# A change to a kernel

A Trainium2 kernel in raw Bass. Each change is traced through the code before it is run; then its result is given, and at the end why.

## The inputs

From the reference program:

~~~python
kernel_name = 'mk_prb_d1_jaxref_r8_5cb91b'
~~~

The reference program's inputs, by name, type and shape:

~~~text
L0_attn_x: float32 [16, 256, 128]
L0_attn_Wq: float32 [128, 128]
L0_attn_bq: float32 [128]
L0_attn_Wk: float32 [128, 128]
L0_attn_bk: float32 [128]
L0_attn_Wv: float32 [128, 128]
L0_attn_bv: float32 [128]
L0_attn_Wo: float32 [128, 128]
L0_attn_bo: float32 [128]
L0_attn_rel_k: float32 [257, 8]
L0_attn_rel_v: float32 [257, 8]
L0_ffn_W1: float32 [512, 128]
L0_ffn_b1: float32 [512]
L0_ffn_W2: float32 [128, 512]
L0_ffn_b2: float32 [128]
~~~

## The kernel

This version passes the check below. Parts that the changes do not touch are left out, as marked.

~~~python
import math
from contextlib import ExitStack
import numpy as np
import concourse.bass as bass
from concourse import mybir
F32 = mybir.dt.float32
F16 = mybir.dt.float16
BF16 = mybir.dt.bfloat16
U32 = mybir.dt.uint32
ALU = mybir.AluOpType
ACT = mybir.ActivationFunctionType
X_AXIS = mybir.AxisListType.X
B, S, D = 16, 256, 128
# ... lines 14 to 17 left out
FF = 4 * D
P = 128
TOK = B * S
KH = S // P
FT = FF // P
# ... lines 23 to 25 left out
QN = 32
# ... lines 27 to 30 left out
COLS = H * QN
CH = 4
NCH = TOK // (CH * P)
# ... lines 34 to 46 left out
def wait(eng, sem, value):
    if isinstance(value, int) and value <= 0:
        return
    eng.wait_ge(sem, value)
def layer_kernel(nc, x, wqT, bq, wkT, bk, wvT, bv, woT, bo, rel_kT, rel_v, w1T, b1, w2T, b2, out):
    ctx = ExitStack()
    with ctx:
        def sb(name, shape, dt):
            return ctx.enter_context(nc.sbuf_tensor(name, shape, dt))
        def sem(name):
            return ctx.enter_context(nc.semaphore(name))
        q_dram = nc.dram_tensor("q_dram", (2, D, TOK), F16, kind="Internal").ap()
        qr_dram = nc.dram_tensor("qr_dram", (2, D, TOK), F16, kind="Internal").ap()
# ... lines 60 to 62 left out
        identf = sb("identf", [P, P], F32)
        identb = sb("identb", [P, P], BF16)
        negid = sb("negid", [P, P], BF16)
        hmask = sb("hmask", [P, HH], F32)
        kst = sb("kst", [KR, G, TOK], F16)
        e4 = sb("e4", [KR, EW], F16)
        qbd = sb("qbd", [KR, 2, G, HH, 8 * QN], F16)
        qrel = sb("qrel", [KR, H, J, 8 * Q0], F16)
        by_q_room = sb("by_q_room", [P, 4 * Q0 * H * J * 2], F16)
        qrel_by_q = by_q_room[0:KR, :].rearrange("p (x q m y) -> p x q m y", x=4, q=Q0, y=2)
        v_sb = sb("v_sb", [P, TOK // P, G, VC], F16)
        gv = sb("gv", [P, NU, RC], F16)
        attT = sb("attT", [P, B, S], F32)
        xr = sb("xr", [P, BG, S, HD], F32)
        big = sb("big", [P, 2 * 8 * KH * COLS], F32)
        probs = big[:, :].bitcast(F16).rearrange("p (s x k b c) -> p s x k b c", s=2, x=2, b=8, k=KH)
        at = [0]
        def carve(shape, dt=F32):
            n = int(np.prod(shape)) * (2 if dt == F16 else 4) // 4
# ... lines 82 to 84 left out
            if dt == F16:
                v = v.bitcast(F16)
            if len(shape) == 1:
                return v
            names = " ".join("abcd"[:len(shape)])
            return v.rearrange(f"p ({names}) -> p {names}", **{c: n for c, n in zip("abcd", shape)})
        x_sb = carve([TOK // P, D])
        xn = carve([2, CH, D])
        xT = carve([2, CH * P])
        hid = carve([2, FT, CH * P], F16)
        q_hi, q_lo = carve([TOK], F16), carve([TOK], F16)
        k_hi, k_lo = carve([TOK], F16), carve([TOK], F16)
        p32 = sb("p32", [P, 2, KH, COLS], F32)
        p32_flat = p32[:, :, :, :].rearrange("p s k c -> p (s k c)")
        w1_sb = p32_flat[:, 0:2 * FF].rearrange("p (w n) -> p w n", w=2)
        eraw = p32_flat[0:KR, 2 * FF:2 * FF + EW]
        gvraw = attT[:, :, :].rearrange("p b s -> p (b s)")[:, 0:NU * HD].rearrange("p (u d) -> p u d", d=HD)
        xr_flat = xr[:, :, :, :].rearrange("p b s d -> p (b s d)")
        place = [0]
        def in_xr(n, dt=F32):
            words = n * (2 if dt == F16 else 4) // 4
            piece = xr_flat[:, place[0]:place[0] + words]
            place[0] += words
            return piece.bitcast(F16) if dt == F16 else piece
# ... lines 109 to 115 stand in the diff
        wo_sb = in_xr(D)
        wv_by_d = in_xr(D)
        place[0] = 0
# ... lines 119 to 125 stand in the diff
        wthr = sb("wthr", [P, 4], F32)
        wneg_flat = attT[:, :, :].rearrange("p b s -> p (b s)")[:, NU * HD:NU * HD + 2 * FF]
        wneg = wneg_flat.rearrange("p (w n) -> p w n", w=2)
        q_rooms = (by_q_room[:, 0:4 * FF], wneg_flat.bitcast(F16), p32_flat[:, 0:2 * FF].bitcast(F16))
        q_nat = [q_rooms[r].rearrange("p (s n b q) -> p s n b q", s=2, n=NQB, b=4) for r in (0, 1, 2, 1)]
        vare = sb("vare", [P, 2, CH], F32)
        rstd = sb("rstd", [P, 2, CH], F32)
        shift = sb("shift", [P, 2, CH], F32)
        neghalf = sb("neghalf", [P, 2 * CH], F32)
        s0 = sb("s0", [P, COLS], BF16)
        mx = sb("mx", [P, COLS], BF16)
        mcol = sb("mcol", [P, 2, G], BF16)
        own = sb("own", [P, 2, D], F32)
        obd_flat = own[:, :, :].rearrange("p s n -> p (s n)")
        stats = obd_flat[:, 0:2 * CH * 6].rearrange("p (s t n) -> p s t n", s=2, t=CH)
        mv = obd_flat[:, 2 * CH * 6:2 * CH * 9].rearrange("p (s t n) -> p s t n", s=2, t=CH)
        ps_s = ctx.enter_context(nc.psum_tensor("ps_s", [P, 2, KH, COLS], F32))
        ps_t = ctx.enter_context(nc.psum_tensor("ps_t", [P, 512], F32))
        ps_o = ctx.enter_context(nc.psum_tensor("ps_o", [P, 512], F32))
        ps_r = ctx.enter_context(nc.psum_tensor("ps_r", [P, 512], F32))
        ps_y = ctx.enter_context(nc.psum_tensor("ps_y", [P, 512], F32))
        q_out = [sem(f"q_out{i}") for i in range(BG)]
        nat_out = [sem(f"nat_out{i}") for i in range(2)]
# ... lines 149 to 170 left out
def stack_keys(eng, v, i, signal):
    cols = bass.ds(i * (2 * CH * P), 2 * CH * P)
# ... lines 173 to 175 left out
def save_rest(eng, v, i, signal):
    own = bass.ds(i * (2 * CH), 2 * CH)
# ... lines 178 to 187 left out
def down_part(nc, v, bank, fs, hid_used):
    for f in fs:
        for t in range(CH):
            for x in range(2):
                ins = nc.tensor.matmul(bank[:, P * t:P * t + P], v["hid"][:, x, f, P * t:P * t + P],
                                       v["w16"][:, 1, P * f:P * f + P], start=(f == 0 and x == 0 and t == 0),
                                       stop=False, skip_group_check=True)
        if hid_used is not None:
            ins.then_inc(hid_used, 1)
def add_bias(nc, v, bank, which):
    return nc.tensor.matmul(bank.rearrange("p (t n) -> p t n", t=CH), v["pick"][0:64, :],
                            v["bhl"][0:64, which, :].rearrange("p (o n) -> p o n", o=1).to_broadcast([64, CH, D]),
                            start=False, stop=True, skip_group_check=True)
def key_low(nc, v, c):
    own = slice(CH * P * c, CH * P * c + CH * P)
    return nc.vector.scalar_tensor_tensor(out=v["k_lo"][:, own], in0=v["ps_r"][:, :], scalar=v["bcol"][:, 1:2],
                                          in1=v["k_hi"][:, own], op0=ALU.add, op1=ALU.subtract)
def value_parts(v, c):
    own = v["v_sb"][:, CH * c:CH * c + CH, :, :]
    return v["ps_y"][:, :].rearrange("p (t g e) -> p t g e", t=CH, g=G), own[:, :, :, 0:VD], own[:, :, :, VD:VC]
def pair_words(v, x, q, n):
    src = v["qrel"][:, :, :, :].rearrange("p h j c -> p (h j c)").bitcast(U32).rearrange("p (m x q) -> p x q m", m=H * J, x=4)
    dst = v["by_q_room"][0:KR, :].bitcast(U32).rearrange("p (x q m) -> p x q m", x=4, q=Q0)
    return src[:, x, q:q + n, :], dst[:, x, q:q + n, :]
def half_pair(nc, v, x, half):
    src, dst = pair_words(v, x, Q0 // 2 * half, Q0 // 2)
    nc.gpsimd.tensor_copy(dst, src).then_inc(v["by_q_ready"], 1)
def build_first(nc, v):
# ... lines 216 to 222 stand in the diff
    wqkv, bvb, bobb, bo2b, onesf, bcol = v["wqkv"], v["bvb"], v["bobb"], v["bo2b"], v["onesf"], v["bcol"]
    wthr, wneg = v["wthr"], v["wneg"]
    w1_sb, wabs, wdiv, rcol = v["w1_sb"], v["wabs"], v["wdiv"], v["rcol"]
    stats, mv, vare, rstd, shift, neghalf = v["stats"], v["mv"], v["vare"], v["rstd"], v["shift"], v["neghalf"]
# ... lines 227 to 232 stand in the diff
    with ctx:
        def sem(name):
            return ctx.enter_context(nc.semaphore(name))
        w_in, b_in, row_in, ff_in, pad_in = sem("w_in"), sem("b_in"), sem("row_in"), sem("ff_in"), sem("pad_in")
        x_in = [sem(f"x_in{i}") for i in range(4)]
        relv_out, gv_in, pads_ready, e_in = sem("relv_out"), sem("gv_in"), sem("pads_ready"), sem("e_in")
        ones_ready, ident_ready, zero_ready = sem("ones_ready"), sem("ident_ready"), sem("zero_ready")
        dve_step, zero_q = sem("dve_step"), sem("zero_q")
        wabs_ready, gamma_ready = sem("wabs_ready"), sem("gamma_ready")
        w1_ready, w2_ready, wv_ready = sem("w1_ready"), sem("w2_ready"), sem("wv_ready")
        var_ready, power_ready, rstd_ready, xn_ready = sem("var_ready"), sem("power_ready"), sem("rstd_ready"), sem("xn_ready")
        xnT_ready, xT_ready = sem("xnT_ready"), sem("xT_ready")
# ... lines 245 to 252 stand in the diff
        x_t = x.rearrange("b (h p) d -> p (b h) d", p=P)
        def tiles(c, n=CH):
            return slice(c * n, c * n + n)
        def third(j):
            return slice(NU // 3 * j, NU // 3 * j + NU // 3)
        def natural(t):
            return t.rearrange("p (b n q) -> p n b q", b=2, q=QN)
        def group_of(c):
            return [g for g, members in enumerate(GROUPS) if c in members][0]
        @block.sync
        def _(sp):
            half = TOK // P // 2
            sp.dma_start(x_sb[:, 0:CH, :], x_t[:, 0:CH, :]).then_inc(x_in[0], 16)
            sp.dma_start(wqkv[:, 0, :], v["wqT"]).then_inc(w_in, 16)
# ... lines 267 to 276 stand in the diff
            sp.dma_start(x_sb[:, half:, :], x_t[:, half:, :]).then_inc(x_in[3], 16)
            sp.dma_start(relv_dram[0:PAD, :], v["rel_v"][0:1, :].to_broadcast([PAD, HD])).then_inc(relv_out, 16)
            sp.dma_start(relv_dram[PAD:PAD + NREL, :], v["rel_v"][:, :]).then_inc(relv_out, 16)
            sp.dma_start(relv_dram[PAD + NREL:2 * S, :],
                         v["rel_v"][NREL - 1:NREL, :].to_broadcast([2 * S - PAD - NREL, HD])).then_inc(relv_out, 16)
            sp.wait_ge(relv_out, 48)
            win = bass.AP(tensor=relv_dram.tensor, offset=0, ap=[[HD, P], [1, NU * HD]])
            sp.dma_start(gvraw.rearrange("p u d -> p (u d)"), win).then_inc(gv_in, 16)
            sp.wait_ge(pads_ready, 2)
            for s in range(PARTS):
                for j in range(J):
                    r0, c0 = 32 * s + HD * j, PAD - (J - 1) + j
                    sp.dma_start(eraw[r0:r0 + HD, c0:c0 + NREL], v["rel_kT"]).then_inc(e_in, 16)
            def queries(i):
                sp.wait_ge(nat_hi_ready, 2 * i + 2)
                sp.wait_ge(nat_lo_ready, 2 * i + 2)
                save_natural(sp, v, i)
            def keys(i):
                sp.wait_ge(klo_ready, 2 * i + 2)
                stack_keys(sp, v, i, kst_in)
            def rest(i):
                sp.wait_ge(y_ready, 2 * i + 2)
# ... lines 299 to 310 left out
            sp.wait_ge(nat_out[0], 32)
            sp.wait_ge(nat_out[1], 32)
            load_queries(sp, v, 0, 0)
            rest(1)
            queries(2)
            keys(2)
            rest(2)
            sp.wait_ge(qhi_ready, NCH)
            save_queries(sp, v, 1, 0)
        @block.scalar
        def _(act):
            act.dma_start(w1_sb[:, 0, :], v["w1T"]).then_inc(ff_in, 16)
            act.dma_start(w1_sb[:, 1, :].rearrange("p (t n) -> p t n", t=FT),
                          v["w2T"].rearrange("(t p) n -> p t n", p=P)).then_inc(ff_in, 16)
            with nc.allow_non_contiguous_dma(reason="end rows of rel_k"):
                for end in range(2):
                    src = bass.AP(tensor=v["rel_kT"].tensor, offset=end * (NREL - 1), ap=[[0, KR // HD], [NREL, HD], [1, 1]])
                    act.dma_start(rcol[:, end:end + 1], src).then_inc(pad_in, 16)
            def copy_xT(c):
                act.wait_ge(xnT_ready, c + 1)
                wait(act, v_ready, c - 1)
                nc.scalar.activation(xT[:, c % 2, :], ps_t[:, :], ACT.Copy).then_inc(xT_ready, 1)
# ... lines 333 to 343 stand in the diff
                    act.wait_ge(w1_ready, 1)
                    act.wait_ge(w2_ready, 1)
                if c == 6:
                    act.wait_ge(nat_out[1], 32)
                    act.wait_ge(qhi_ready, 4)
                    act.wait_ge(qlo_ready, 4)
                nc.scalar.activation(q_nat[c // 2][:, 0, :, 2 * (c % 2):2 * (c % 2) + 2, :], natural(ps_o[:, :]),
                                     ACT.Identity, bias=bcol[:, 0:1]).then_inc(nat_hi_ready, 1)
            def normalize(c):
                act.wait_ge(rstd_ready, group_of(c) + 1)
                wait(act, xnT_ready, c - 1)
                for t in range(CH):
                    last = nc.scalar.activation(xn[:, c % 2, t, :], x_sb[:, c * CH + t, :], ACT.Identity,
                                                bias=shift[:, c % 2, t:t + 1], scale=rstd[:, c % 2, t:t + 1])
                last.then_inc(xn_ready, 1)
            act.wait_ge(x_in[0], 16)
            normalize(0)
            act.wait_ge(w_in, 48)
# ... lines 362 to 368 stand in the diff
                        if c + 1 == first:
                            act.wait_ge(x_in[i], 16)
                    normalize(c + 1)
                query_high(c)
                for f in range(FT):
                    hidden(c, f)
                act.wait_ge(k_ready, c + 1)
                nc.scalar.activation(k_hi[:, tiles(c, CH * P)], ps_r[:, :], ACT.Identity,
# ... lines 377 to 382 stand in the diff
                if c in GV_CHUNKS:
                    j = GV_CHUNKS.index(c)
                    act.wait_ge(gv_in, 16)
                    nc.scalar.activation(gv[:, third(j), 0:HD], gvraw[:, third(j), :], ACT.Copy).then_inc(gv_hi_ready, 1)
            act.wait_ge(qlo_ready, NCH)
            save_queries(act, v, 1, 1)
        @block.gpsimd
        def _(pool):
            nc.gpsimd.memset(identf[:, :], 0.0).then_inc(zero_ready, 1)
            nc.gpsimd.memset(onesf, 1.0).then_inc(ones_ready, 1)
            nc.gpsimd.memset(neghalf[:, :], -0.5).then_inc(ones_ready, 1)
# ... lines 394 to 400 stand in the diff
                own = slice(members[0] % 2, members[0] % 2 + len(members))
                nc.gpsimd.tensor_tensor(rstd[:, own, :].rearrange("p a t -> p (a t)"),
                                        vare[:, own, :].rearrange("p a t -> p (a t)"),
                                        neghalf[:, 0:CH * len(members)], ALU.pow).then_inc(power_ready, 1)
                pool.wait_ge(power_ready, g + 1)
                nc.gpsimd.tensor_tensor(shift[:, own, :].rearrange("p a t -> p (a t)"),
                                        mv[:, own, :, :].rearrange("p a t n -> p (a t) n")[:, :, 0],
                                        rstd[:, own, :].rearrange("p a t -> p (a t)"), ALU.mult).then_inc(rstd_ready, 1)
            def residues(part, s, c):
                pool.wait_ge((nat_hi_ready, nat_lo_ready)[s], c + 1)
                own = part.rearrange("p (n j x q y) -> p n j x q y", n=NQB, j=J, x=B // 2, y=2)[:, :, :, c, :, :]
                for b in range(2):
# ... lines 413 to 430 stand in the diff
                    residues(q_hi, 0, c).then_inc(qhi_ready, 1)
                residues(q_lo, 1, c).then_inc(qlo_ready, 1)
                if c == E_CHUNK:
                    pool.wait_ge(qlo_ready, c + 1)
                    pool.wait_ge(e_hi_ready, 1)
                    nc.gpsimd.tensor_tensor(e4[32:64, :], eraw[32:64, :], e4[32:64, :], ALU.subtract).then_inc(v["e_ready"], 1)
                    pool.wait_ge(v["e_ready"], 1)
                if c in GV_CHUNKS:
                    j = GV_CHUNKS.index(c)
                    pool.wait_ge(gv_hi_ready, j + 1)
                    nc.gpsimd.tensor_tensor(gv[:, third(j), 2 * HD:RC], gvraw[:, third(j), :], gv[:, third(j), 0:HD], ALU.subtract)
                if c == BY_Q_CHUNK:
                    pool.wait_ge(v["qrel_in"], 16 * PARTS * 4)
                    pool.wait_ge(nat_out[0], 32)
                    for part in range(2):
                        half_pair(nc, v, 0, part)
        @block.vector
        def _(dve):
            done = [0]
            def step(ins):
                done[0] = done[0] + 1
                ins.then_inc(dve_step, 1)
                dve.wait_ge(dve_step, done[0])
            def sums(c):
                for t in range(CH):
                    last = nc.vector.bn_stats(stats[:, c % 2, t, :], x_sb[:, c * CH + t, :])
                return last
            def variance(g, last):
# ... lines 459 to 461 left out
                nc.vector.tensor_tensor(m[:, :, 0], st[:, :, 1], st[:, :, 4], ALU.add)
                nc.vector.tensor_tensor(m[:, :, 1], st[:, :, 1], st[:, :, 4], ALU.subtract)
                step(nc.vector.tensor_tensor(m[:, :, 2], st[:, :, 2], st[:, :, 5], ALU.add))
                nc.vector.tensor_scalar(m[:, :, 0], m[:, :, 0], -0.5, None, ALU.mult)
                nc.vector.tensor_scalar(m[:, :, 2], m[:, :, 2], 1.0 / D, LN_EPS, ALU.mult, ALU.add)
                step(nc.vector.tensor_tensor(m[:, :, 1], m[:, :, 1], m[:, :, 1], ALU.mult))
                nc.vector.scalar_tensor_tensor(out=vare[:, own, :].rearrange("p a t -> p (a t)"), in0=m[:, :, 1], scalar=0.25,
                                               in1=m[:, :, 2], op0=ALU.mult, op1=ALU.add).then_inc(var_ready, 1)
            def low_input(c):
                dve.wait_ge(xhi_ready, c + 1)
                nc.vector.tensor_tensor(xT16[:, c % 2, 1, :], ps_t[:, :], xT16[:, c % 2, 0, :], ALU.subtract).then_inc(xlo_ready, 1)
            def query_low(c):
                dve.wait_ge(nat_hi_ready, c + 1)
                for b in range(2):
                    hi, lo = (q_nat[c // 2][:, s, :, 2 * (c % 2) + b, :] for s in range(2))
                    ins = nc.vector.scalar_tensor_tensor(
                        out=lo, in0=ps_o[:, S * b:S * b + S].rearrange("p (n q) -> p n q", q=QN),
                        scalar=bcol[:, 0:1], in1=hi, op0=ALU.add, op1=ALU.subtract)
                ins.then_inc(nat_lo_ready, 1)
            def add_hidden(c):
                dve.wait_ge(f_ready, c + 1)
                nc.vector.tensor_tensor(x_sb[:, tiles(c), :], ps_f.rearrange("p (t n) -> p t n", t=CH),
# ... lines 484 to 496 stand in the diff
            dve.wait_ge(ff_in, 32)
            for w in range(2):
                last = nc.vector.tensor_reduce(wabs[:, w:w + 1], w1_sb[:, w, :], X_AXIS, ALU.add,
                                               apply_absolute_value=True)
            last.then_inc(wabs_ready, 1)
            dve.wait_ge(x_in[1], 16)
            variance(1, sums(1))
            dve.wait_ge(gamma_ready, 1)
            step(nc.vector.tensor_scalar(wdiv[:, :], ps_f[:, 0:2], 1.0 / (FF * D), Q_EPS, ALU.mult, ALU.add))
            step(nc.vector.tensor_scalar(wthr[:, 0:2], wdiv[:, :], 0.5, None, ALU.mult))
            step(nc.vector.tensor_scalar(wthr[:, 2:4], wdiv[:, :], -0.5, None, ALU.mult))
            def ternary(w, signal):
                step(nc.vector.tensor_scalar(wneg[:, w, :], w1_sb[:, w, :], wthr[:, 2 + w:3 + w], None, ALU.is_lt))
                nc.vector.scalar_tensor_tensor(out=w16[:, w, :], in0=w1_sb[:, w, :], scalar=wthr[:, w:w + 1],
                                               in1=wneg[:, w, :], op0=ALU.is_gt, op1=ALU.subtract).then_inc(signal, 1)
            ternary(0, w1_ready)
# ... lines 513 to 529 stand in the diff
                    sums(2)
                if c == 1:
                    dve.wait_ge(x_in[3], 16)
                if c + 3 < NCH:
                    last = sums(c + 3)
                    if c % 2 == 0:
                        variance(group_of(c + 3), last)
            for c in range(NCH):
                if c > 0:
                    next_sums(c)
# ... lines 540 to 545 stand in the diff
                    hidden_low(c, f)
                if c < NCH - 1:
                    dve.wait_ge(khi_ready, c + 1)
                    key_low(nc, v, c).then_inc(klo_ready, 1)
                    low_input(c + 1)
                    values(c)
                if 0 < c < 4:
                    nc.vector.memset(gv[:, third(c - 1), HD:2 * HD], 1.0)
                if c == 4:
                    dve.wait_ge(ident_ready, 1)
                    nc.vector.tensor_copy(identb[:, :], identf[:, :])
                    nc.vector.tensor_scalar(negid[:, :], identf[:, :], -1.0, None, ALU.mult)
                    nc.vector.tensor_reduce(hmask[:, :], identf[:, :].rearrange("p (q h) -> p h q", h=HH), X_AXIS, ALU.add)
                if c == 0:
                    ternary(1, w2_ready)
                    dve.wait_ge(pad_in, 32)
                    mid = PAD + M
                    nc.vector.tensor_copy(eraw[:, 0:mid], rcol[:, 0:1].to_broadcast([KR, mid])).then_inc(pads_ready, 1)
                    nc.vector.tensor_copy(eraw[:, mid:], rcol[:, 1:2].to_broadcast([KR, EW - mid])).then_inc(pads_ready, 1)
        @block.tensor
        def _(pe):
            def transpose(c):
                pe.wait_ge(xn_ready, c + 1)
                wait(pe, xlo_ready, c)
                for t in range(CH):
# ... lines 571 to 585 stand in the diff
            nc.tensor.matmul(ps_f[:, 0:2], onesf, wabs[:, :], start=True, stop=True).then_inc(gamma_ready, 1)
            pe.wait_ge(ident_ready, 1)
            transpose(0)
            pe.wait_ge(w_in, 48)
            for c in range(NCH):
                pe.wait_ge(xT_ready, c + 1)
                wait(pe, nat_lo_ready, c)
                nc.tensor.matmul(ps_o[:, :], wqkv[:, 0, :], xT[:, c % 2, :], start=True, stop=True).then_inc(q_ready, 1)
# ... lines 594 to 599 stand in the diff
                    if c == 1:
                        pe.wait_ge(w2_ready, 1)
                        pe.wait_ge(bias_ready, 1)
                    down(c - 1, 0)
                    down(c - 1, 1)
                up(c, 2)
                if c > 0:
                    down(c - 1, 2)
                    down(c - 1, 3)
                    add_bias(nc, v, ps_f, 0).then_inc(f_ready, 1)
                up(c, 3)
                wait(pe, klo_ready, c)
# ... lines 612 to 618 stand in the diff
                for t in range(CH):
                    nc.tensor.matmul(ps_y[:, P * t:P * t + P], xT[:, c % 2, P * t:P * t + P], wv_by_d,
                                     start=(t == 0), stop=False, skip_group_check=True)
                add_bias(nc, v, ps_y[:, :], 1).then_inc(v_ready, 1)
def build_main(nc, v):
    q_out, nat_out = v["q_out"], v["nat_out"]
    kst, e4, qbd, qrel, qrel_by_q, v_sb, gv, probs = v["kst"], v["e4"], v["qbd"], v["qrel"], v["qrel_by_q"], v["v_sb"], v["gv"], v["probs"]
    s0, p32, rT, land, rrden, wo_sb = v["s0"], v["p32"], v["rT"], v["land"], v["rrden"], v["wo_sb"]
    attT, mx, mcol, rel_dram = v["attT"], v["mx"], v["mcol"], v["rel_dram"]
    own, hmask = v["own"], v["hmask"]
    identb, negid = v["identb"], v["negid"]
    ps_s, ps_o, ps_r, ps_y = v["ps_s"], v["ps_o"], v["ps_r"], v["ps_y"]
    ps_tb = v["ps_t"][:, 0:COLS // 2].bitcast(BF16).rearrange("p (g n) -> p g n", g=G)
    PIECE = 8 * QN // 4
    NDMA = PARTS * 4
    LOADS = G
    HALVES = (((2, 1), (3, 0)), ((3, 1),), (), (), ((0, 0),), ((0, 1),), ((1, 0), (1, 1)), ((2, 0),))
    y_dram, out, ps_t = v["y_dram"], v["out"], v["ps_t"]
    OUT_PARTS = [(bg, qh) for qh in range(KH) for bg in range(BG)]
    NT = TOK // P
    y_sb = v["big"][:, 0:NT * D].rearrange("p (t n) -> p t n", n=D)
    y_v, y_src = (t.rearrange("p (b h) d -> p h b d", h=KH) for t in (y_sb, y_dram))
    banks = ((ps_s[:, 0, 0, :], ps_s[:, 0, 1, :]), (ps_s[:, 1, 0, :], ps_s[:, 1, 1, :]), (ps_s[:, 0, 0, :], ps_s[:, 0, 1, :]), (ps_t[:, :], ps_o[:, :]))
# ... lines 642 to 647 left out
    with ctx:
        def sem(name):
            return ctx.enter_context(nc.semaphore(name))
# ... lines 651 to 709 left out
        def _(pool):
            def low_part(qb, k):
# ... lines 712 to 718 left out
                nc.gpsimd.tensor_tensor(probs[:, k // 8, 1, 1, k % 8, :], p32[:, k % 2, 1, :],
                                        probs[:, k // 8, 0, 1, k % 8, :], ALU.subtract).then_inc(lo1_ready, 1)
# ... lines 721 to 760 left out
        def _(sp):
# ... lines 762 to 777 left out
            def body(qb, last):
                for bg in range(BG):
# ... lines 780 to 791 left out
                    wait(sp, scores_ready, 8 * (su - 1))
# ... lines 793 to 822 left out
        def _(pe):
            def scores(qb, k):
# ... lines 825 to 828 left out
                if isinstance(qb, int) and qb == 0 and S * k == (NCH - 2) * CH * P:
                    pe.wait_ge(v["kst_last"], 16 * PARTS * G)
                for kh in range(KH):
                    wait(pe, (exp0_ready, exp_ready)[kh], UNITS * qb + k - 1)
                    bank = ps_s[:, k % 2, kh, :]
                    for g in range(G):
                        rhs = qbd[:, k // 8, g, :, QN * (k % 8):QN * (k % 8) + QN]
                        nc.tensor.matmul(bank[:, P * g:P * g + P], kst[:, g, S * k + P * kh:S * k + P * kh + P], rhs,
                                         start=(g == 0), stop=False, skip_group_check=True)
                    for q in range(Q0):
                        rhs = qrel_by_q[:, k % 8 // 2, q, :, k % 2]
                        first = ESTART - QN * qb + P * kh - J * q
                        ins = nc.tensor.matmul(bank.rearrange("p (h q j) -> p h q j", q=Q0, j=J)[:, :, q, :], e4[:, first:first + P],
                                               rhs.rearrange("p (h j) -> p h j", j=J),
                                               start=False, stop=(q == Q0 - 1), skip_group_check=True)
                    ins.then_inc((half_ready, scores_ready)[kh], 1)
            def pv(qb, k):
# ... lines 846 to 848 left out
                wait(pe, own_ready, n // 2)
                room = slice(P * (n % 2), P * (n % 2) + P)
                for kh in range(KH):
                    for x, low in ((0, 0), (1, 0), (0, 1)):
                        for g in range(G):
                            val = v_sb[:, KH * k + kh, g, VD * low:VD * low + VD]
                            ins = nc.tensor.matmul(ps_o[32 * g:32 * g + 32, room], val, probs[:, k // 8, x, kh, k % 8, P * g:P * g + P],
                                                   start=(kh == 0 and x == 0 and low == 0), stop=(kh == KH - 1 and low == 1),
                                                   skip_group_check=True)
                ins.then_inc(pv_ready, 1)
            def relative(qb, bg, part):
                first, last = sum(REL_PARTS[:part]), sum(REL_PARTS[:part + 1])
                ends = (qb, bg, first) >= (NQB - 1, BG - 1, QH)
                bank = ps_y if ends else ps_r
                if first % QH == 0 and not ends:
                    wait(pe, rel_moved, 2 * (BG * qb + bg) + first // QH)
# ... lines 865 to 871 left out
                for kh in range(KH):
                    for x in range(2):
                        rows = (RC, 2 * HD)[x]
                        for j in range(4):
                            q = first - 4 * s + 4 * j + s
                            part_of = probs[:, bg, x, kh, :, :].rearrange("p b (g q h) -> p (b g) q h", g=G, h=HH)[:, :, q, :]
                            ins = nc.tensor.matmul(bank[32 * j:32 * j + rows, own], gv[:, P * kh + S - 1 - q - QN * qb, 0:rows], part_of,
                                                   start=(first % QH == 0 and kh == 0 and x == 0), stop=(kh == KH - 1 and x == 1),
                                                   skip_group_check=True)
                if last % QH == 0:
                    ins.then_inc(rel_ready, 1)
# ... lines 883 to 893 left out
            def turn_back(half):
                bank = (ps_r, ps_y)[half]
                pe.wait_ge(turned, half + 1)
                for low in range(2):
                    nc.tensor.matmul(bank[:, 0:P], rT[:, half, 2 * P * low:2 * P * low + P], identf[:, :],
                                     start=(low == 0), stop=False, skip_group_check=True)
                pe.wait_ge(spread_ready, half + 1)
                nc.tensor.matmul(bank[:, P:2 * P], rT[:, half, P:2 * P], identf[:, :], start=False, stop=True,
                                 skip_group_check=True).then_inc(back_ready, 1)
            def project(m):
# ... lines 904 to 914 left out
                for half in range(2):
                    wait(pe, y_sum_ready, half + 1 if m == 2 else 0)
                    for b in range(4):
                        b0 = 8 * bg + 4 * half + b
                        ins = nc.tensor.matmul(banks[m][half][:, P * b:P * b + P], attT[:, b0, P * qh:P * qh + P], wo_sb,
                                               start=True, stop=True)
                    ins.then_inc(out_ready, 1)
            def body(qb, last):
                for k in range(UNITS):
# ... lines 924 to 931 left out
                    wait(pe, mcol_ready, n)
                    for g in range(G):
                        ins = nc.tensor.transpose(ps_tb[:, g, :], mx[:, P * g:P * g + P], identb[:, :])
                    ins.then_inc(maxT_ready, 1)
# ... lines 936 to 940 left out
                    for kh in range(KH):
                        for g in range(G):
                            ins = nc.tensor.matmul(ps_s[:, k % 2, kh, P * g:P * g + P],
                                                   mcol[:, k % 2, g:g + 1].to_broadcast([P, P]), negid[:, :],
                                                   start=False, stop=(g == G - 1), skip_group_check=True)
                        ins.then_inc((shifted0, shifted)[kh], 1)
# ... lines 947 to 964 left out
        def _(act):
            def copy_half(qb, k):
                n = UNITS * qb + k
                act.wait_ge(half_ready, n + 1)
                wait(act, max_ready, n)
                nc.scalar.activation(s0[:, :], ps_s[:, k % 2, 0, :], ACT.Copy).then_inc(half_copied, 1)
            def move_relative(qb, bg, half):
                done = 2 * (BG * qb + bg) + half + 1
                act.wait_ge(rel_ready, done)
                wait(act, rel_out[half], 16 * (BG * qb + bg))
                nc.scalar.activation(rT[:, half, :].rearrange("p (h s b) -> p h s b", h=H, b=8),
                                     ps_r[:, :].rearrange("p (s b h) -> p h s b", s=4, h=H), ACT.Copy).then_inc(rel_moved, 1)
            def exponentials(qb, k):
                n = UNITS * qb + k
                act.wait_ge(shifted0, n + 1)
                wait(act, lo0_ready, n)
                heads_last(ps_y[:, :], k, 0).then_inc(exp0_ready, 1)
                act.wait_ge(shifted, n + 1)
                wait(act, lo1_ready, n - 1)
                heads_last(p32[:, k % 2, 1, :], k, 1).then_inc(exp_ready, 1)
            def heads_last(dst, k, kh):
                return nc.scalar.activation(dst.rearrange("p (g q h) -> p g q h", g=G, h=HH),
                                            ps_s[:, k % 2, kh, :].rearrange("p (g h q) -> p g q h", g=G, h=HH), ACT.Exp, scale=SCALE)
            def high_part(qb, k, kh):
                n = UNITS * qb + k
                if kh == 0:
                    act.wait_ge(exp0_ready, n + 1)
                    if k % 8 == 0:
                        wait(act, rel_ready, 2 * (BG * qb + k // 8 - 1))
# ... lines 994 to 1003 left out
                nc.scalar.activation(probs[:, k // 8, 0, kh, k % 8, :], (ps_y[:, :], p32[:, k % 2, 1, :])[kh],
                                     ACT.Copy).then_inc((hi0_ready, hi_ready)[kh], 1)
# ... lines 1006 to 1029 left out
        def _(dve):
            def maximum(qb, k):
# ... lines 1032 to 1034 left out
                nc.vector.tensor_tensor(mx[:, :], s0[:, :], ps_s[:, k % 2, 1, :], ALU.max).then_inc(max_ready, 1)
            def low_part(qb, k):
                dve.wait_ge(hi0_ready, UNITS * qb + k + 1)
                nc.vector.tensor_tensor(probs[:, k // 8, 1, 0, k % 8, :], ps_y[:, :],
                                        probs[:, k // 8, 0, 0, k % 8, :], ALU.subtract).then_inc(lo0_ready, 1)
            def own_pair(qb, k):
                pair = (UNITS * qb + k) // 2
                dve.wait_ge(pv_ready, 2 * pair + 2)
                wait(dve, out_summed, pair)
                nc.vector.tensor_tensor(own[:, :, :].rearrange("p s (q h) -> p (s q) h", h=HH),
                                        ps_o[:, 0:2 * P].rearrange("p (q h) -> p q h", h=HH),
                                        hmask[:, :].rearrange("p (o h) -> p o h", o=1).to_broadcast([P, 2 * QN, HH]),
# ... lines 1047 to 1054 left out
            def denominators(m, piece):
                if piece == 0:
                    dve.wait_ge(land_in[m % 2], 16 * LOADS * (m // 2 + 1))
                if piece == 0:
                    wait(dve, att_ready, m - 1)
# ... lines 1060 to 1062 left out
            def body(qb, last):
                for k in range(UNITS):
                    n = UNITS * qb + k
                    dve.wait_ge(maxT_ready, n + 1)
                    wait(dve, shifted, n - 1)
                    nc.vector.tensor_reduce(mcol[:, k % 2, :], ps_tb, X_AXIS, ALU.max).then_inc(mcol_ready, 1)
                    if qb == 0 and k == 2:
                        dve.wait_ge(rest_ready, 1)
                        own = bass.ds(TOK // P - CH, CH)
                        nc.vector.tensor_tensor(v["x_sb"][:, own, :], ps_r[:, :].rearrange("p (t n) -> p t n", t=CH),
# ... lines 1073 to 1093 left out
            v4, v_hi, v_lo = value_parts(v, NCH - 1)
            nc.vector.tensor_copy(v_hi, v4).then_inc(last_value_high, 1)
            dve.wait_ge(last_value_high, 1)
            nc.vector.tensor_tensor(v_lo, v4, v_hi, ALU.subtract)
            maximum(0, 0)
            loop(dve, body)
            def turn(half):
# ... lines 1101 to 1109 left out
                nc.vector.tensor_copy(den, own.to_broadcast([P, G, HD, HH])).then_inc(spread_ready, 1)
            def finish(half):
                bank = (ps_r, ps_y)[half]
                sums = block_of_att(BG * NQB - 1)[:, 4 * half:4 * half + 4]
                added, spread = (bank[:, P * i:P * i + P].rearrange("p (x s b) -> p x b s", x=4, s=4) for i in range(2))
# ... lines 1115 to 1143 left out
def kernel(**inputs):
    import concourse.bacc as bacc
    from concourse.bass_utils import run_bass_kernel_spmd
    names = {"L0_attn_x": "x", "L0_attn_Wq": "wqT", "L0_attn_bq": "bq", "L0_attn_Wk": "wkT", "L0_attn_bk": "bk",
             "L0_attn_Wv": "wvT", "L0_attn_bv": "bv", "L0_attn_Wo": "woT", "L0_attn_bo": "bo",
             "L0_attn_rel_k": "rel_kT", "L0_attn_rel_v": "rel_v", "L0_ffn_W1": "w1T", "L0_ffn_b1": "b1",
# ... lines 1150 to 1161 left out
~~~

## The check

Each version is built for the chip and then run in the instruction-level simulator with its race detector on. The run must end, and the outputs must be finite and agree with the reference within bounds. A version can fail by a data race, a semaphore race, a deadlock, NaN or inf, wrong values, a read of memory that it has not written, or a refusal by the build. The simulator fills memory that was never written with NaN and refuses most reads of bytes that still belong to an earlier tile.

## Change 1, to the kernel above

~~~diff
--- before.py
+++ after.py
@@ -109,7 +109,8 @@
         wqkv = in_xr(3 * D).rearrange("p (w n) -> p w n", w=3)
         bvb, bobb, bo2b, onesf = in_xr(D), in_xr(D), in_xr(D), in_xr(P)
         w16 = in_xr(2 * FF, F16).rearrange("p (w n) -> p w n", w=2)
-        hf = in_xr(2 * CH * P).rearrange("p (s n) -> p s n", s=2)
+        b1f, b1hl = in_xr(FF), in_xr(FF, F16)
+        place[0] += FF // 2
         xT16 = in_xr(4 * CH * P, F16).rearrange("p (s x n) -> p s x n", s=2, x=2)
         bhl = in_xr(2 * D, F16).rearrange("p (w n) -> p w n", w=2)
         pick = in_xr(P, F16)
@@ -119,7 +120,7 @@
         land = in_xr(2 * 4 * 8 * QN).rearrange("p (s x y n) -> p s x y n", s=2, x=8, y=4)
         rrden = in_xr(2 * 8 * QN).rearrange("p (s n) -> p s n", s=2)
         rT = in_xr(2 * 512).rearrange("p (s n) -> p s n", s=2)
-        bcol = sb("bcol", [P, 2 + FT], F32)
+        bcol = sb("bcol", [P, 2], F32)
         rcol = sb("rcol", [KR, 2], F32)
         wabs = sb("wabs", [P, 2], F32)
         wdiv = sb("wdiv", [P, 2], F32)
@@ -216,7 +217,7 @@
     x = v["x"]
     relv_dram = v["relv_dram"]
     q_nat = v["q_nat"]
-    w16, hf, xT16, bhl, pick = v["w16"], v["hf"], v["xT16"], v["bhl"], v["pick"]
+    w16, xT16, bhl, pick, b1f, b1hl = v["w16"], v["xT16"], v["bhl"], v["pick"], v["b1f"], v["b1hl"]
     x_sb, xn, xT, hid = v["x_sb"], v["xn"], v["xT"], v["hid"]
     q_hi, q_lo, k_hi, k_lo = v["q_hi"], v["q_lo"], v["k_hi"], v["k_lo"]
     e4, v_sb, gv, gvraw, eraw = v["e4"], v["v_sb"], v["gv"], v["gvraw"], v["eraw"]
@@ -227,6 +228,7 @@
     identf, identb, negid, hmask, wv_by_d = v["identf"], v["identb"], v["negid"], v["hmask"], v["wv_by_d"]
     ps_s, ps_t, ps_o, ps_r, ps_y = v["ps_s"], v["ps_t"], v["ps_o"], v["ps_r"], v["ps_y"]
     ps_f = ps_s[:, 1, 1, :]
+    ps_h = (ps_s[:, 0, 0, :], ps_s[:, 0, 1, :], ps_s[:, 1, 0, :])
     E_CHUNK, GV_CHUNKS, BY_Q_CHUNK = 2, (3, 4, 5), 6
     GROUPS = ((0,), (1,), (2, 3), (4, 5), (6, 7))
     ctx = ExitStack()
@@ -245,8 +247,10 @@
         q_ready, k_ready, v_ready = sem("q_ready"), sem("k_ready"), sem("v_ready")
         nat_hi_ready, nat_lo_ready = sem("nat_hi_ready"), sem("nat_lo_ready")
         qhi_ready, khi_ready, qlo_ready, klo_ready = sem("qhi_ready"), sem("khi_ready"), sem("qlo_ready"), sem("klo_ready")
+        pick_zero, pick_ready, b1_in, b1_hi_ready, b1_ready = sem("pick_zero"), sem("pick_ready"), sem("b1_in"), sem("b1_hi_ready"), sem("b1_ready")
+        v_hi_ready = sem("v_hi_ready")
         v_copied, h_ready, hid_used, f_ready, y_ready = sem("v_copied"), sem("h_ready"), sem("hid_used"), sem("f_ready"), sem("y_ready")
-        hhi_ready, hlo_ready, xhi_ready, xlo_ready = sem("hhi_ready"), (sem("hlo_ready0"), sem("hlo_ready1")), sem("xhi_ready"), sem("xlo_ready")
+        hhi_ready, hlo_ready, xhi_ready, xlo_ready = sem("hhi_ready"), sem("hlo_ready"), sem("xhi_ready"), sem("xlo_ready")
         bias_ready, e_hi_ready, gv_hi_ready = sem("bias_ready"), sem("e_hi_ready"), sem("gv_hi_ready")
         nat_out, q_out, kst_in, y_out = v["nat_out"], v["q_out"], v["kst_in"], v["y_out"]
         block = ctx.enter_context(nc.Block())
@@ -267,10 +271,9 @@
             sp.dma_start(x_sb[:, CH:2 * CH, :], x_t[:, CH:2 * CH, :]).then_inc(x_in[1], 16)
             sp.dma_start(wqkv[:, 1, :], v["wkT"]).then_inc(w_in, 16)
             sp.dma_start(wqkv[:, 2, :], v["wvT"]).then_inc(w_in, 16)
+            sp.dma_start(b1f[0:64, :], v["b1"].rearrange("(o d) -> o d", o=1).to_broadcast([64, FF])).then_inc(b1_in, 16)
             sp.dma_start(bcol[:, 0:1], v["bq"].rearrange("(p o) -> p o", o=1)).then_inc(b_in, 16)
             sp.dma_start(bcol[:, 1:2], v["bk"].rearrange("(p o) -> p o", o=1)).then_inc(b_in, 16)
-            with nc.allow_non_contiguous_dma(reason="512 bias values"):
-                sp.dma_start(bcol[:, 2:2 + FT], v["b1"].rearrange("(t p) -> p t", p=P)).then_inc(b_in, 16)
             for t, src in ((bvb, "bv"), (bobb, "bo"), (bo2b, "b2")):
                 sp.dma_start(t, v[src].rearrange("(o d) -> o d", o=1).to_broadcast([P, D])).then_inc(row_in, 16)
             sp.dma_start(x_sb[:, 2 * CH:half, :], x_t[:, 2 * CH:half, :]).then_inc(x_in[2], 16)
@@ -333,11 +336,12 @@
                 nc.scalar.activation(xT16[:, c % 2, 0, :], ps_t[:, :], ACT.Copy).then_inc(xhi_ready, 1)
             def hidden(c, f):
                 act.wait_ge(h_ready, c * FT + f + 1)
-                wait(act, hlo_ready[1 - f // 2], FT // 2 * (c + f // 2 - 1) + f % 2 + 1)
-                nc.scalar.activation(hf[:, f % 2, :], ps_s[:, 0, f % 2, :], ACT.Relu, bias=bcol[:, 2 + f:3 + f])
                 wait(act, hid_used, (c - 1) * FT + f + 1)
-                nc.scalar.activation(hid[:, 0, f, :], ps_s[:, 0, f % 2, :], ACT.Relu,
-                                     bias=bcol[:, 2 + f:3 + f]).then_inc(hhi_ready, 1)
+                nc.scalar.activation(hid[:, 0, f, :], ps_h[(c * FT + f) % 3], ACT.Relu).then_inc(hhi_ready, 1)
+            def value_high(c):
+                act.wait_ge(v_ready, c + 1)
+                v4, v_hi, v_lo = value_parts(v, c)
+                nc.scalar.activation(v_hi, v4, ACT.Copy).then_inc(v_hi_ready, 1)
             def query_high(c):
                 act.wait_ge(q_ready, c + 1)
                 if c == 2:
@@ -362,7 +366,7 @@
             nc.scalar.activation(wv_by_d.rearrange("p (g d h) -> p g d h", g=G, d=HD),
                                  wqkv[:, 2, :].rearrange("p (g h d) -> p g d h", g=G, d=HD), ACT.Copy).then_inc(wv_ready, 1)
             copy_xT(0)
-            act.wait_ge(b_in, 48)
+            act.wait_ge(b_in, 32)
             for c in range(NCH):
                 if c < NCH - 1:
                     for i, first in enumerate((0, 1, 2, 4)):
@@ -377,6 +381,7 @@
                                      bias=bcol[:, 1:2]).then_inc(khi_ready, 1)
                 if c < NCH - 1:
                     copy_xT(c + 1)
+                    value_high(c)
                 if c == E_CHUNK:
                     act.wait_ge(e_in, 16 * PARTS * J)
                     nc.scalar.activation(e4[:, :], eraw[:, :], ACT.Copy).then_inc(e_hi_ready, 1)
@@ -394,7 +399,12 @@
             pool.wait_ge(zero_ready, 1)
             nc.gpsimd.affine_select(out=identf[:, :], in_=identf[:, :], compare_op=ALU.not_equal, fill=1.0, base=0,
                                     pattern=[[-1, P]], channel_multiplier=1).then_inc(ident_ready, 1)
+            nc.gpsimd.memset(pick[0:64, :], 0.0).then_inc(pick_zero, 1)
+            pool.wait_ge(pick_zero, 1)
+            for row in (0, 32):
+                nc.gpsimd.memset(pick[row:row + 1, :], 1.0).then_inc(pick_ready, 1)
             pool.wait_ge(ones_ready, 2)
+            pool.wait_ge(pick_ready, 2)
             def inverse_deviation(g):
                 members = GROUPS[g]
                 pool.wait_ge(var_ready, g + 1)
@@ -413,18 +423,18 @@
                     ins = nc.gpsimd.tensor_copy(own[:, :, :, :, b],
                                                 q_nat[c // 2][:, s, :, 2 * (c % 2) + b, :].rearrange("p n (q j) -> p n j q", j=J))
                 return ins
-            def hidden_low(c, f):
-                pool.wait_ge(hhi_ready, c * FT + f + 1)
-                nc.gpsimd.tensor_tensor(hid[:, 1, f, :], hf[:, f % 2, :], hid[:, 0, f, :], ALU.subtract).then_inc(hlo_ready[0], 1)
             nc.gpsimd.memset(v["qbd"][:, :, :, :, :].rearrange("p s g h c -> p (s g h c)").bitcast(F32), 0.0).then_inc(zero_q, 1)
             nc.gpsimd.memset(v["qrel"][:, :, :, :].rearrange("p h j c -> p (h j c)").bitcast(F32), 0.0).then_inc(zero_q, 1)
             inverse_deviation(0)
+            pool.wait_ge(b1_in, 16)
+            nc.gpsimd.tensor_copy(b1hl[0:64, :], b1f[0:64, :]).then_inc(b1_hi_ready, 1)
+            pool.wait_ge(b1_hi_ready, 1)
+            nc.gpsimd.tensor_tensor(b1hl[32:64, :], b1f[32:64, :], b1hl[32:64, :], ALU.subtract).then_inc(b1_ready, 1)
+            pool.wait_ge(b1_ready, 1)
             inverse_deviation(1)
             for c in range(NCH):
                 if c > 0:
                     residues(q_hi, 0, c).then_inc(qhi_ready, 1)
-                hidden_low(c, 0)
-                hidden_low(c, 1)
                 if c % 2 == 0 and c + 2 < NCH:
                     inverse_deviation(group_of(c + 2))
                 if c == 0:
@@ -484,13 +494,11 @@
                                         x_sb[:, tiles(c), :], ALU.add).then_inc(y_ready, 1)
             def hidden_low(c, f):
                 dve.wait_ge(hhi_ready, c * FT + f + 1)
-                nc.vector.tensor_tensor(hid[:, 1, f, :], hf[:, f % 2, :], hid[:, 0, f, :],
-                                        ALU.subtract).then_inc(hlo_ready[1], 1)
+                nc.vector.scalar_tensor_tensor(out=hid[:, 1, f, :], in0=ps_h[(c * FT + f) % 3], scalar=0.0,
+                                               in1=hid[:, 0, f, :], op0=ALU.max, op1=ALU.subtract).then_inc(hlo_ready, 1)
             def values(c):
-                dve.wait_ge(v_ready, c + 1)
+                dve.wait_ge(v_hi_ready, c + 1)
                 v4, v_hi, v_lo = value_parts(v, c)
-                nc.vector.tensor_copy(v_hi, v4).then_inc(v_copied, 1)
-                dve.wait_ge(v_copied, 2 * c + 1)
                 nc.vector.tensor_tensor(v_lo, v4, v_hi, ALU.subtract).then_inc(v_copied, 1)
             dve.wait_ge(x_in[0], 16)
             variance(0, sums(0))
@@ -513,17 +521,14 @@
             low_input(0)
             dve.wait_ge(row_in, 48)
             step(nc.vector.tensor_tensor(bo2b, bo2b, bobb, ALU.add))
-            nc.vector.memset(pick[0:64, :], 0.0)
             nc.vector.tensor_copy(bhl[0:64, 0, :], bo2b[0:64, :])
             by_d = "p (g h d) -> p g d h"
             step(nc.vector.tensor_copy(bhl[0:64, 1, :].rearrange("p (g d h) -> p g d h", g=G, d=HD),
                                        bvb[0:64, :].rearrange(by_d, g=G, d=HD)))
-            for row in (0, 32):
-                nc.vector.memset(pick[row:row + 1, :], 1.0)
             nc.vector.tensor_tensor(bhl[32:64, 0, :], bo2b[32:64, :], bhl[32:64, 0, :], ALU.subtract)
             low_bias = bhl[32:64, 1, :].rearrange("p (g d h) -> p g d h", g=G, d=HD)
             nc.vector.tensor_tensor(low_bias, bvb[32:64, :].rearrange(by_d, g=G, d=HD), low_bias, ALU.subtract).then_inc(bias_ready, 1)
-            dve.wait_ge(b_in, 48)
+            dve.wait_ge(b_in, 32)
             def next_sums(c):
                 if c == 0:
                     dve.wait_ge(x_in[2], 16)
@@ -540,6 +545,8 @@
                 query_low(c)
                 if c == 0:
                     next_sums(c)
+                for f in range(FT // 2):
+                    hidden_low(c, f)
                 if c > 0:
                     add_hidden(c - 1)
                 for f in range(FT // 2, FT):
@@ -571,15 +578,16 @@
                     ins = nc.tensor.transpose(ps_t[:, P * t:P * t + P], xn[:, c % 2, t, :], identf[:, :])
                 ins.then_inc(xnT_ready, 1)
             def up(c, f):
-                wait(pe, hhi_ready, c * FT + f - 1)
+                wait(pe, hlo_ready, c * FT + f - 2)
+                bank = ps_h[(c * FT + f) % 3]
                 for x in range(2):
-                    ins = nc.tensor.matmul(ps_s[:, 0, f % 2, :], w16[:, 0, P * f:P * f + P], xT16[:, c % 2, x, :],
-                                           start=(x == 0), stop=(x == 1))
-                ins.then_inc(h_ready, 1)
+                    nc.tensor.matmul(bank, w16[:, 0, P * f:P * f + P], xT16[:, c % 2, x, :], start=(x == 0), stop=False)
+                nc.tensor.matmul(bank, b1hl[0:64, P * f:P * f + P], pick[0:64, 0:1].to_broadcast([64, CH * P]),
+                                 start=False, stop=True).then_inc(h_ready, 1)
             def down(c, f):
                 if f == 0:
                     wait(pe, y_ready, c)
-                pe.wait_ge(hlo_ready[f // 2], FT // 2 * c + f % 2 + 1)
+                pe.wait_ge(hlo_ready, FT * c + f + 1)
                 down_part(nc, v, ps_f, (f,), hid_used)
             pe.wait_ge(ones_ready, 2)
             pe.wait_ge(wabs_ready, 1)
@@ -594,6 +602,9 @@
                 if c == 0:
                     pe.wait_ge(w1_ready, 1)
                 pe.wait_ge(xlo_ready, c + 1)
+                if c == 0:
+                    pe.wait_ge(pick_ready, 2)
+                    pe.wait_ge(b1_ready, 1)
                 up(c, 0)
                 up(c, 1)
                 if c > 0:
@@ -612,7 +623,7 @@
                 nc.tensor.matmul(ps_r[:, :], wqkv[:, 1, :], xT[:, c % 2, :], start=True, stop=True).then_inc(k_ready, 1)
                 if c < NCH - 1:
                     transpose(c + 1)
-                wait(pe, v_copied, 2 * c)
+                wait(pe, v_copied, c)
                 if c == 0:
                     pe.wait_ge(wv_ready, 1)
                     pe.wait_ge(bias_ready, 1)
~~~

### Trace

1. Hunks in order.
 - Layout: `hf` (1024 words of `xr`) becomes `b1f`, `b1hl` and a skip.
 - `bcol` shrinks to `[P, 2]`.
 - Unpacking: `hf` goes, `b1f, b1hl` come in. New `ps_h` names three banks of `ps_s`.
 - Semaphores: `pick_zero, pick_ready, b1_in, b1_hi_ready, b1_ready, v_hi_ready` are new; `hlo_ready` becomes one.
 - SP: `b1` goes to `b1f[0:64]`; `b_in` now totals 32.
 - ACT: `hidden` writes only `hid[:, 0]`, without bias; `value_high` is new.
 - Pool: writes `pick` and `b1hl`, loses `hidden_low`.
 - DVE: `hidden_low` for all four f from PSUM, `values` loses its copy, `pick` memsets go.
 - PE: `up` has three matmuls over three banks; waits on `hlo_ready`, `v_copied`, `pick_ready`, `b1_ready` change.

2. Layout. `b1f` is 512 words, `b1hl` 512 halves = 256 words, the skip `FF // 2` = 256: total 1024, what `hf` took (2*4*128). So `xT16`, `bhl`, `pick` and `wo_sb` keep their offsets. The filling of `v` is left out; `v["b1f"]` and `v["b1hl"]` must come from there, and nothing printed shows a lack.

3. Bias operand. Who writes every byte read by `b1hl[0:64, P * f:P * f + P]`? The DMA fills `b1f[0:64]`; Pool waits `b1_in` 16, copies rows 0-63 to f16, waits `b1_hi_ready`, subtracts in rows 32-63, increments `b1_ready`. Rows 0-31 hold the high part, 32-63 the remainder. `pick` is zero on rows 0-63, then rows 0 and 32 are 1.0 after `pool.wait_ge(pick_zero, 1)`. The product is row 0 plus row 32: high plus low, about 22 bits of b1 for all 512 columns. The other rows multiply finite numbers by zero. PE waits `pick_ready` 2 and `b1_ready` 1 before `up(0, 0)`. That also covers `add_bias`, which reads `pick` and comes later on PE. The DVE `bias_ready` no longer speaks for `pick`, but need not.

4. Legality. Moving operand: 64 partitions, 512 columns, step 0, f16, against f16 stationary 64x128; output is one 2 KiB bank. The Trainium skill's PSUM page says a matmul output fits one bank and that a later matmul without the first flag accumulates where the bits are set. The x=0 matmul has start, x=1 and the bias do not, over the same 128x512 region. Pool touches only SBUF here. DVE `scalar_tensor_tensor` has one PSUM input and one SBUF input, as the same page requires: max(ps, 0) - hi. The result equals the old relu minus hi.

5. The three banks. COLS is 512 (H=16, QN=32 by `G` and `HH` usage), so each `ps_s` slice is one bank; `ps_f` is the fourth and stays apart from `ps_h`. With n = 4c+f, `up` writes bank n%3 after `hlo_ready >= n-2`, that is after low n-3, the last user of that bank. n=0,1,2 need no wait; n=3 waits 1 (low 0, bank 0); n=14 waits 12 (low 11, bank 2); n=31 waits 29 (low 28, bank 1). ACT read n-3 before `hhi_ready`, which low n-3 awaited. ACT and DVE on one bank are ordered by `hhi_ready`. No collision.

6. `hid` reuse. ACT writes `hid[:, 0, f]` of chunk c after `hid_used` >= 4(c-1)+f+1, set by `down(c-1, f)`, which itself waits `hlo_ready` 4(c-1)+f+1. So DVE's previous read and PE's reads are past. DVE's write of `hid[:, 1, f]` follows `hhi_ready`, hence the same wait. Closed.

7. Deadlock, c=0. PE: q, `up` 0,1,2 free, `up(0,3)` needs low 0. DVE reaches it after `query_low(0)` (needs `nat_hi_ready` 1) and `next_sums(0)` (DMA only). ACT gives `query_high(0)` after `normalize(1)`, needing `rstd_ready` 2; Pool gives that after the b1 work, which waits only on a DMA and itself. Then k, `transpose(1)`, v matmuls; ACT k_hi, `copy_xT(1)`, `value_high(0)`; DVE `key_low`, `low_input(1)`, `values(0)`, `ternary(1)`. No cycle.

8. Deadlock, c=1 and on. `up(c,0)`, `up(c,1)` need lows of chunk c-1, all done. `down(c-1,0)`, `down(c-1,1)` raise `hid_used`, so ACT does `hidden(c,0)`, `hidden(c,1)`; DVE does lows 0 and 1 and then `add_hidden(c-1)`, which needs `f_ready` c. PE reaches that through `up(c,2)` (hlo 4c, done) and `down` 2,3 (hlo up to 4c, done). `up(c,3)` needs 4c+1, given by low 0 before `add_hidden`. Chunk 7 has no transpose and no `values`; nothing there waits for them.

9. Value path. `values(c)` increments `v_copied` once, so PE's `wait(pe, v_copied, c)` means `values(c-1)` is done before `ps_y` is overwritten; ACT's read precedes it through `v_hi_ready`. For c=7 the copy is in the main part, with `last_value_high`, untouched. ACT writes `v_sb` 0:VD and DVE VD:VC: disjoint. `value_high(c)` waits `v_ready` c+1; those matmuls need `values(c-1)`, which needs ACT work already issued. Closed.

10. Removed Pool waits. Pool's `hidden_low` waited on `hhi_ready`, so it followed `normalize(c+1)`. Does `inverse_deviation(group_of(c+2))` now overwrite `rstd`/`shift` while ACT reads them? For c=2,4: `residues(q_hi, 0, c)` first waits `nat_hi_ready` c+1, issued on ACT after `normalize(c+1)`; the Trainium skill's PSUM page calls ScalarE's queue strict FIFO. For c=0 there is no residue first, but the step waits `var_ready` 3, from `next_sums(0)`, which on DVE follows `query_low(0)` and its wait on `nat_hi_ready` 1, after `normalize(1)`. Closed for each.

11. The reverse direction: DVE `variance(2)` writes `mv` and `vare`, which Pool reads for groups 0 and 1. `rstd_ready` 2 precedes `normalize(1)`, then `query_high(0)`, then `query_low(0)`, then `next_sums(0)`. For c=2, `normalize(2)` precedes `query_low(1)`. No path went through the old low part.

12. `xT16` slots: ACT's copy for c+2 follows `hidden(c+1, 3)`, so PE's reads of c are over, since `h_ready` now sits on the bias matmul, the last of three. `b_in`: two DMAs, 32, both waiters say 32. `bcol` columns 0 and 1 are the only ones read in printed lines. On DVE the `pick` memsets were independent of `bhl`, and the `step` before the subtractions remains.

13. Weighing. No printed line leaves a race, a starved wait or an unwritten read. The riskiest new access is Pool's write of `rstd` and `shift` at c=0 with its old wait gone; `dve.wait_ge(nat_hi_ready, c + 1)` in `query_low`, ahead of `next_sums(0)`, closes it through `var_ready`. Next is the three-bank reuse, closed by `wait(pe, hlo_ready, c * FT + f - 2)`. The forecast is a pass, with the left-out lines as the remaining doubt.

Verdict before the run: it passes the check (chance of passing: 90 in 100).

### Result

The version passed the check. It also gave the right result on a Trainium2 chip.

## Why change 1 passed

A near version failed with a data race:

~~~text
RaceCondition: Serialization hazard (Pool instruction with Q7 core 0 writing SBUF partitions 32-47 then Pool instruction with Q7 core 2 writing SBUF partitions 32-47): the earlier instruction is Pool instruction #12 and engine Pool is only synchronized with Pool instructions through #10 when the current instruction issues; two Q7 cores both reading, or both writing, the same 16 SBUF partitions at the same time can corrupt data and hang the Pool engine (seen on trn2 hardware). Make the Pool engine wait for the earlier instruction's completion before it issues the current one.
Earlier instruction:
[cut]
~~~

From that version to this one:

~~~diff
--- before.py
+++ after.py
@@ -111,4 +111,5 @@
         w16 = in_xr(2 * FF, F16).rearrange("p (w n) -> p w n", w=2)
         b1f, b1hl = in_xr(FF), in_xr(FF, F16)
+        place[0] += FF // 2
         xT16 = in_xr(4 * CH * P, F16).rearrange("p (s x n) -> p s x n", s=2, x=2)
         bhl = in_xr(2 * D, F16).rearrange("p (w n) -> p w n", w=2)
@@ -120,5 +121,5 @@
         rrden = in_xr(2 * 8 * QN).rearrange("p (s n) -> p s n", s=2)
         rT = in_xr(2 * 512).rearrange("p (s n) -> p s n", s=2)
-        bcol = sb("bcol", [P, 2 + FT], F32)
+        bcol = sb("bcol", [P, 2], F32)
         rcol = sb("rcol", [KR, 2], F32)
         wabs = sb("wabs", [P, 2], F32)
@@ -404,4 +405,5 @@
                 nc.gpsimd.memset(pick[row:row + 1, :], 1.0).then_inc(pick_ready, 1)
             pool.wait_ge(ones_ready, 2)
+            pool.wait_ge(pick_ready, 2)
             def inverse_deviation(g):
                 members = GROUPS[g]
@@ -429,4 +431,5 @@
             pool.wait_ge(b1_hi_ready, 1)
             nc.gpsimd.tensor_tensor(b1hl[32:64, :], b1f[32:64, :], b1hl[32:64, :], ALU.subtract).then_inc(b1_ready, 1)
+            pool.wait_ge(b1_ready, 1)
             inverse_deviation(1)
             for c in range(NCH):
~~~

The place most easily broken is Pool's own queue. `nc.gpsimd.memset(pick[row:row + 1, :], 1.0)` with row 32 starts at partition 32, so Q7 core 0 writes there; the following `qbd` memset starts at 0, so core 2 serves partitions 32-47. Likewise the `b1hl[32:64, :]` subtraction starts at 32, and `inverse_deviation(1)` then writes `rstd` from partition 0.

The deciding rule is the message's: Pool must wait for the earlier instruction before another core writes the same 16 partitions. The Trainium skill's GPSIMD page supplies the ground: consecutive Pool instructions are no barrier between the cores.

`pool.wait_ge(pick_ready, 2)` and `pool.wait_ge(b1_ready, 1)` close the two places; the near version had neither. Its message names core 0, then core 2, on 32-47. The pair is likely the row-32 memset and the `qbd` memset: "synchronized ... through #10" against #12 fits, if waits are not counted, the waited `pick_zero` memset with the row-0 memset between. The subtraction directly follows an awaited copy. Its own failure without `b1_ready` alone is not run.

The message gives the values 32-47 but not the tensors. Elsewhere, the three PSUM banks are kept apart by `wait(pe, hlo_ready, c * FT + f - 2)`.

The trace in hindsight. The forecast was right. Steps 5, 6, 8 and 10 carry the bank, `hid`, ordering and removed-wait questions, and the trace's counts hold: n=31 waits 29, `b_in` totals 32, the layout totals 1024 words. Step 3 quotes the waits inside the bias work but never asks whether Pool's cores, counted from start partition 32, meet those of the next Pool instruction; that real risk is missing, and step 13 names another access as riskiest. Step 2 rests on the left-out filling of `v`, and step 5 on left-out values of `H`, `G` and `HH`. The run settles the first doubt.

To carry over. When a change adds a Pool instruction whose operand starts at a partition other than 0, check that a wait or an explicit drain on Pool completes it before a Pool instruction with another start follows, if different Q7 cores would be both reading, or both writing, the same 16 partitions.
